# A change to a kernel

A Trainium2 kernel in raw Bass. Each change is traced through the code before it is run; then its result is given, and at the end why.

## The inputs

From the reference program:

~~~python
kernel_name = 'mk_gnn_resnorm_d2_gnn_r8_77a32c'
~~~

The reference program's inputs, by name, type and shape:

~~~text
x: float32 [6250, 128]
src: int32 [200000]
dst: int32 [200000]
edge_attr_128: float32 [200000, 128]
L0_gnn_msg_W1: float32 [384, 128]
L0_gnn_msg_b1: float32 [128]
L0_gnn_msg_W2: float32 [128, 128]
L0_gnn_msg_b2: float32 [128]
L0_gnn_upd_W1: float32 [256, 128]
L0_gnn_upd_b1: float32 [128]
L0_gnn_upd_W2: float32 [128, 128]
L0_gnn_upd_b2: float32 [128]
L0_gnn_ln_gamma: float32 [128]
L0_gnn_ln_beta: float32 [128]
L1_gnn_W1: float32 [256, 128]
L1_gnn_b1: float32 [128]
L1_gnn_W2: float32 [128, 128]
L1_gnn_b2: float32 [128]
~~~

## The kernel

This version passes the check below. Parts that the changes do not touch are left out, as marked.

~~~python
import numpy as np
import concourse.bass as bass
from concourse import mybir
from contextlib import ExitStack
F32, BF16, F16, I32 = mybir.dt.float32, mybir.dt.bfloat16, mybir.dt.float16, mybir.dt.int32
ALU = mybir.AluOpType
ACT = mybir.ActivationFunctionType
AX = mybir.AxisListType
N_NODES, N_EDGES, D = 6250, 200000, 128
P = 128
QT, GQ = 4, 7
GT = QT * GQ
GE = GT * P
GROUPS = -(-N_EDGES // GE)
TILES = GROUPS * GT
QUADS = GROUPS * GQ
EP = TILES * P
NB = -(-N_NODES // P)
NP_ = NB * P
NW = NP_ + P
# ... lines 21 to 33 left out
CQ, RE = 2, 3
CE = CQ * QT * P
UB, LAST_B, FINE = 4, 46, 28
SLACK = 40
# ... lines 38 to 43 stand in the diff
CLEARED = 96
CH = 7
CHUNKS = NB // CH
PARTS = [(0, 13), (13, 25), (25, 37), (37, NB)]
CN = CH * P
HN = CN // 2
# ... lines 50 to 61 left out
def plan_visits(units):
    done, visits, s = [0] * GROUPS, [], 0
    while sum(done) < GROUPS * NB:
        ready = max([hi for lo, hi, s0 in units if s0 + U_LEN <= s], default=0)
        zeroed = max([hi for lo, hi, s0 in units if s0 + 1 <= s], default=0)
# ... lines 67 to 105 left out
    slot, before, offset, pieces, landed, used, late = {}, {}, {}, {}, {}, {}, 0
# ... lines 107 to 127 left out
    at, last = {}, 0
    for s in sorted(VISITS_AT):
        last = max(last, s - (AHEAD if s >= QUADS + AHEAD + LEAD else LEAD), -1 if BEFORE[s] is None else BEFORE[s])
# ... lines 131 to 134 left out
    bank, freed, last = [], [], [None, None]
# ... lines 136 to 156 left out
def bass_gnn_two_layers(nc, x_nm, xT, eT, src_pt, dst_pt, src_row, dst_row, dst_first, dst_last,
                        mW1, mb1, mW2, mb2, uW1, ub1, uW2, ub2, gamma, beta, W1, b1, W2, b2, out,
                        force_general=False):
    def dram(name, shape, dt):
        return nc.dram_tensor(name, shape, dt).ap()
    P_d = dram("P_d", (NP_, D), F32)
# ... lines 163 to 170 left out
    with ExitStack() as top:
        def sem(name, ctx=top):
            return ctx.enter_context(nc.semaphore(name))
        def sb(name, shape, dt=F32, ctx=top):
            return ctx.enter_context(nc.sbuf_tensor(name, shape, dt))
        sumT = sb("sumT", [P, NW])
        deg = sb("deg", [P, NW])
        flag = sb("flag", [1, 1], I32)
        offs = sb("offs", [1, QUADS], I32)
        gbase = sb("gbase", [1, GROUPS], I32)
        ident = sb("ident", [P, P])
# ... lines 182 to 188 left out
        iotaK = [sb(f"iotaK{j}", [P, KR, A2 * w // KR + 2], F16) for j, (w0, w) in enumerate(WIN)]
        wc = sb("wc", [P, D])
        eps_col = sb("eps_col", [P, 1])
        biases = [sb(f"bias{k}", [BK, D], BF16) for k in range(3)]
        rdeg_in = sem("rdeg_in")
        w1, w2, b1_sb, b2bc = sb("l1_w1", [P, 2, D]), sb("l1_w2", [P, D]), sb("l1_b1", [P, 1]), sb("l1_b2", [P, D])
        l1_in = sem("l1_in")
# ... lines 196 to 209 stand in the diff
            names = locals()
            edges = run_parts(nc, (build_prepare, build_edges), ("", ""), lambda n: sem(n, both), names)
        unused = edges["fast_only"]
        with ExitStack() as ctx:
            build_nodes(nc, ctx, lambda n: unused.pop() if unused else sem(n, ctx), lambda n, s, d=F32: sb(n, s, d, ctx), locals())
def run_parts(nc, builders, prefixes, sem, v):
    parts = []
    for build, prefix in zip(builders, prefixes):
        with ExitStack() as ctx:
            parts.append(build(nc, ctx, sem, lambda n, s, d=F32: ctx.enter_context(nc.sbuf_tensor(prefix + n, s, d)), v))
# ... lines 220 to 242 left out
def build_prepare(nc, ctx, sem, sb, v):
    P_d, Q_d, rel_d = v["P_d"], v["Q_d"], v["rel_d"]
    pid_i, pid, ident, identb, iota = v["pid_i"], v["pid"], v["ident"], v["identb"], v["iota"]
    flag, offs, gbase, pidq = v["flag"], v["offs"], v["gbase"], v["pidq"]
    zrow, onesb = v["zrow"], v["onesb"]
# ... lines 248 to 278 stand in the diff
    st_q = [sem(f"st_q{i}") for i in range(QR)]
    zeroed = sem("zeroed")
    def sync(sp):
        sp.dma_start(wab[:], v["mW1"][0:2 * D, :].rearrange("(c k) n -> k c n", c=2)).then_inc(w_in, 16)
# ... lines 283 to 294 stand in the diff
            sp.dma_start(v["ub1_sb"][:], v["ub1"].rearrange("(n a) -> n a", a=1)).then_inc(u_in, 16)
        for to, a in ((v["ub2bc"], v["ub2"]), (v["gbc"], v["gamma"]), (v["bbc"], v["beta"])):
            sp.dma_start(to[:], a.partition_broadcast(P)).then_inc(u_in, 16)
        sp.wait_ge(made, 6)
        sp.dma_start(Q_d[NP_:NW, :], zeros[:]).then_inc(st_z, 16)
        for c in range(CHUNKS):
# ... lines 301 to 309 stand in the diff
                sp.wait_ge(rel_ready, 1)
                for k in range(2):
                    sp.dma_start(rel_d.rearrange("(g k c) -> k g c", k=2, c=RC)[k], relR[k * GROUPS:(k + 1) * GROUPS, :]).then_inc(st_r, 16)
            if c == 5:
                sp.wait_ge(st_r, 32)
                for i in range(RE):
                    sp.dma_start(v["rel_c"][i][:], rel_d[i * CE:(i + 1) * CE].partition_broadcast(KQ)).then_inc(v["r_in"][i], 16)
    def gpsimd(pool):
        pool.iota(pid_i[:], [[0, 1]], base=0, channel_multiplier=1).then_inc(made, 1)
        pool.iota(iota[:], [[1, P]], base=0, channel_multiplier=0, allow_small_or_imprecise_dtypes=True).then_inc(made, 1)
        pool.memset(ident[:], 0.0).then_inc(made, 1)
        pool.memset(identb[:], 0.0).then_inc(made, 1)
        pool.memset(zeros[:], 0.0).then_inc(made, 1)
# ... lines 323 to 326 left out
        pool.iota(first_i[:], [[0, 1]], base=0, channel_multiplier=GE * N_NODES // N_EDGES).then_inc(made, 1)
# ... lines 328 to 333 left out
        for t, (w0, w) in zip(iotaK, WIN):
            n = A2 * w // KR
            pool.iota(t[:, :, 0:n], [[n, KR], [1, n]], base=w0, **wide).then_inc(made, 1)
        pool.wait_ge(made, 10)
        for m in (ident, identb):
            pool.affine_select(out=m[:], in_=m[:], compare_op=ALU.not_equal, fill=1.0, base=0,
                               pattern=[[-1, P]], channel_multiplier=1).then_inc(made, 1)
        pool.wait_ge(s_in, 16)
        for c in range(GT):
# ... lines 343 to 385 stand in the diff
                act.dma_start(RB_i[k * GROUPS:(k + 1) * GROUPS, :],
                              firsts[0:TILES].rearrange("(g t) -> g t", t=GT)[:, 0:1]).then_inc(r_in, 16)
        act.dma_start(F_i[:], bass.AP(firsts.tensor, firsts.offset, [[GT, GROUPS], [1, GT + 1]])).then_inc(t_in, 16)
# ... lines 389 to 398 stand in the diff
        def first_part(c):
            act.wait_ge(qf_out, c + 1)
            if c >= QR:
                act.wait_ge(st_q[c % QR], 16 * (c // QR))
            nc.scalar.activation(Qst[c % QR][:, :, 0, :], qf[c % 2][:], ACT.Copy).then_inc(q1_out, 1)
# ... lines 404 to 428 stand in the diff
            n[0] += 1
            ins.then_inc(dv, 1)
            dve.wait_ge(dv, n[0])
        V = nc.vector
# ... lines 433 to 443 stand in the diff
            Fq = q3(F)[:, :, 0:1].broadcast_to([GROUPS, GQ, QT])
            V.tensor_tensor(q3(dF[:]), q3(F), Fq, ALU.subtract)
            link(V.tensor_tensor(q3(dL[:]), q3(L_i[:]), Fq, ALU.subtract))
            for j, (w0, w) in enumerate(WIN):
                V.tensor_scalar(q3(bad[:, 0, :])[:, :, j], q3(dF[:])[:, :, j], float(w0), None, ALU.is_lt)
                V.tensor_scalar(q3(bad[:, 1, :])[:, :, j], q3(dL[:])[:, :, j], float(w0 + w - 1), None, ALU.is_gt)
            last = V.tensor_tensor(bad[:, 2, :], F_i[:, 1:GT + 1], F, ALU.is_le)
            link(last)
            off = q3(F)[:, :, 0]
            V.tensor_tensor(dF[:, 0:GQ], off, F_i[:, 0:1].broadcast_to([GROUPS, GQ]), ALU.subtract)
            dve.wait_ge(made, 6)
            V.tensor_tensor(dF[:, GQ:GQ + 1], F_i[:, 0:1], first_i[0:GROUPS, :], ALU.subtract)
            V.tensor_tensor(dL[:, 1:GQ], off[:, 1:GQ], off[:, 0:GQ - 1], ALU.subtract)
            link(V.tensor_tensor(dL[:, GQ:GQ + 1], L_i[:, GT - 1:GT], F_i[:, 0:1], ALU.subtract))
            V.tensor_scalar(bad[:, 3, 1:GQ], dL[:, 1:GQ], float(W0 - 1), None, ALU.is_gt)
            V.tensor_tensor(dL[:, 2 * GQ:3 * GQ], q3(L_i[:])[:, :, QT - 1], F_i[:, 0:1].broadcast_to([GROUPS, GQ]),
                            ALU.subtract).then_inc(dv, 1)
            n[0] += 1
            dve.wait_ge(dv, n[0])
            for q in range(GQ):
                V.tensor_scalar(bad[:, 5, q:q + 1], dF[:, q:q + 1], float(NLO[q]), None, ALU.is_lt)
                V.tensor_scalar(bad[:, 5, GQ + q:GQ + q + 1], dL[:, 2 * GQ + q:2 * GQ + q + 1], float(NLO[q] + WN - 1), None,
                                ALU.is_gt)
            V.tensor_scalar(bad[:, 4, 0:1], dL[:, GQ:GQ + 1], float(GW - 1), None, ALU.is_gt)
            V.tensor_scalar(bad[:, 4, 3:4], dF[:, GQ:GQ + 1], float(SLACK), None, ALU.is_gt)
# ... lines 469 to 475 stand in the diff
            link(V.tensor_scalar(offs[:], orow[:], 0.0, float(LASTQ), ALU.max, ALU.min))
            V.tensor_scalar(gbase[:], F1[:, :, 0], 0.0, float(NP_ - 1), ALU.max, ALU.min)
        dve.wait_ge(made, 1)
        link(V.tensor_scalar(pid_i[:], pid_i[:], 171.0, None, ALU.mult))
        link(V.tensor_scalar(pid_i[:], pid_i[:], 9, None, ALU.arith_shift_right))
# ... lines 481 to 497 stand in the diff
                dve.wait_ge(q1_out, c + 1)
                if c >= 2:
                    dve.wait_ge(q3_out, c - 1)
                V.tensor_tensor(qr[c % 2][:], qf[c % 2][:], Qst[c % QR][:, :, 0, :], ALU.subtract).then_inc(r_out, 1)
            if i >= 2:
# ... lines 503 to 518 stand in the diff
        for i in range(PR):
            eng.wait_ge(st_p[i], 16 * len(range(i, CHUNKS, PR)))
    def banks_read(eng):
        eng.wait_ge(weights_ready, 1)
# ... lines 523 to 529 stand in the diff
    iotaL, iotaN, iotaK = v["iotaL"], v["iotaN"], v["iotaK"]
    sumT, deg, eps_col, biases, u_in = v["sumT"], v["deg"], v["eps_col"], v["biases"], v["u_in"]
    gath, src_i, g_in = v["gath"], v["src_i"], v["g_in"]
    eT_c, rel_c, wab = v["eT_c"], v["rel_c"], v["wab"]
    u1a, wagg, bagg, u2, ub1, ub2bc, gbc, bbc = (v[n] for n in ("u1a", "wagg", "bagg", "u2", "ub1_sb", "ub2bc", "gbc", "bbc"))
    ps_pre = [ctx.enter_context(nc.psum_tensor(f"ps_pre{k}", [P, QT * D], F32)) for k in range(2)]
    ps_cnt = ctx.enter_context(nc.psum_tensor("ps_cnt", [P, 2, 512], F32))
    ps_sum = ctx.enter_context(nc.psum_tensor("ps_sum", [P, 512], F32))
    ps_l1 = [ctx.enter_context(nc.psum_tensor(f"ps_l1{k}", [P, 512], F32)) for k in range(2)]
# ... lines 539 to 546 left out
    with ExitStack() as shared:
        gen = general_path(nc, shared, lambda n: next(either), lambda n, s, d=F32: shared.enter_context(nc.sbuf_tensor(n, s, d)),
# ... lines 549 to 565 left out
    first_i = [v["first_i0"], sb("first_i1", [P, GT], I32)]
# ... lines 567 to 570 left out
    blk_i, low_i = sb("blk_i", [P, GT], I32), sb("low_i", [P, GT], I32)
# ... lines 572 to 578 left out
    pre = [sb(f"pre{k}", [P, QT * D]) for k in range(2)]
# ... lines 580 to 585 left out
    xT_l = [gath[:, i, :] for i in range(GQ)] + [xT_u]
    x_l = [t[:, UB * D:2 * UB * D] for t in eT_c] + [t[:].rearrange("p t n -> p (t n)") for t in h] + [
        hT_u, z_u[:].rearrange("p j n -> p (j n)"), xT1_u]
    hT_l, z_l = pre, [t[:, 0:UB * D] for t in eT_c]
    ps_h, ps_y = ps_pre, [ps_cnt[:, k, :] for k in range(2)]
# ... lines 591 to 597 stand in the diff
    turn_mm, turned = v["turn_mm"], v["turned"]
    nodes = sem("nodes")
# ... lines 600 to 602 left out
    pre_add, silu, cnt_copy = sem("pre_add"), sem("silu"), sem("cnt_copy")
    carried = sem("carried")
    changed = sem("sums_changed")
    dv = sem("key_parts")
# ... lines 607 to 623 left out
        lo, hi = LAST_UNITS[w]
        return slice(lo * P, hi * P), hi - lo
# ... lines 626 to 631 stand in the diff
            sp.dma_start(Qw[g % 2][:, 0, :], bass.AP(first.tensor, first.offset, [[D, KQ], [1, D]])).then_inc(q_in[g % 2], 16)
            sp.dma_start(Qw[g % 2][:, 1:GQ, :], bass.AP(rest.tensor, rest.offset, [[D, KQ], [3 * D * (NLO[2] - NLO[1]), GQ - 1],
# ... lines 634 to 640 stand in the diff
        def load_visits(s):
            r = SLOT[s]
            if BEFORE[s] is not None:
                sp.wait_ge(l1_mm, VISITS_AT[BEFORE[s]][-1] + 1)
            if r >= RA:
                sp.wait_ge(cnt_mm, NQ)
            if r >= RA + 2:
                sp.wait_ge(c_out[(r - RA - 2) // 3], 16 * len(PARTS) * (GROUPS // 2))
# ... lines 649 to 692 left out
        def fast():
            load_q(0)
            load_ids(1)
            v["table_stored"](sp)
            for s in range(ENDQ):
                g, q = divmod(s, GQ)
                if q == 1 and 1 <= g < GROUPS - 1:
                    sp.wait_ge(sum_mm, g * GQ)
                    load_ids(g + 1)
                unit_loads(s)
                unit_degrees(s)
# ... lines 704 to 709 stand in the diff
            sp.wait_ge(dg_io, 64 * len(UNITS))
            for r in range(RZ):
                sp.wait_ge(l_out[r], 16 * len(range(r, len(LAST_UNITS), RZ)))
        def general(sp):
            for i in range(RE):
                sp.wait_ge(r_in[i], 16)
# ... lines 716 to 723 stand in the diff
        def load_last(w):
            cols, n = last_columns(w)
            r = w % RL
            if w == 0:
                pool.wait_ge(pre_add, NQ)
                pool.wait_ge(sum_mm, NQ)
            u = next(u for u, (b0, b1, s0) in enumerate(UNITS) if LAST_UNITS[w][1] <= b1)
# ... lines 731 to 736 left out
                pool.wait_ge(l_z, w - RL + 1)
            pool.dma_start(xT_l[r][:, 0:n * P], v["x1T_d"][:, cols]).then_inc(l_xT_in[r], 16)
# ... lines 739 to 755 stand in the diff
                cols, n = last_columns(w)
                pool.wait_ge(changed, CHANGE["visit", LAST_VISIT[w]])
                pool.wait_ge(dg_io, 64 * (1 + next(u for u, (b0, b1, s0) in enumerate(UNITS) if LAST_UNITS[w][1] <= b1)))
# ... lines 759 to 772 stand in the diff
            Fq = first_i[k][:].rearrange("p (q t) -> p q t", t=QT)[:, :, 0:1].broadcast_to([P, GQ, QT])
# ... lines 774 to 781 stand in the diff
            for j, (w0, w) in enumerate(WIN):
# ... lines 783 to 788 stand in the diff
        def expand(s):
            c, o = s // CQ, (s % CQ) * QT * P
            if s % CQ == 0:
                dve.wait_ge(r_in[c % RE], 16 * (c // RE + 1))
            if s >= 2:
                dve.wait_ge(pre_mm, s - 1)
            V.tensor_scalar(nodeE[s % 2][:], rel_c[c % RE][:, o:o + QT * P], pidq[0:KQ, s % GQ:s % GQ + 1], None, ALU.is_equal).then_inc(nodes, 1)
# ... lines 796 to 805 left out
        def add(s):
            g, q = divmod(s, GQ)
            dve.wait_ge(pre_mm, s + 1)
            if s >= 2:
                dve.wait_ge(silu, s - 1)
# ... lines 811 to 818 stand in the diff
            if g >= 1:
                dve.wait_ge(changed, CHANGE["sums", g] - 1)
            V.tensor_tensor(sumT[:, bass.ds(base, P)], ps_sum[:, 0:P], sumT[:, bass.ds(base, P)], ALU.add)
            V.tensor_tensor(deg[0:1, bass.ds(base, P)], ps_sum[0:1, P:2 * P], deg[0:1, bass.ds(base, P)],
                            ALU.add).then_inc(changed, 1)
# ... lines 824 to 835 left out
        def add_visits(s):
# ... lines 837 to 839 left out
            for i, base in zip(ids, bases):
                dve.wait_ge(changed, CHANGE["visit", i] - 1)
                V.tensor_tensor(sumT[:, bass.ds(base, GW)], l1_part(i), sumT[:, bass.ds(base, GW)],
                                ALU.add).then_inc(changed, 1)
# ... lines 844 to 862 left out
        def link(ins):
            parts[0] += 1
            ins.then_inc(u_dv, 1)
            dve.wait_ge(u_dv, parts[0])
# ... lines 867 to 955 left out
        def fast():
# ... lines 957 to 962 left out
            for s in range(ENDQ):
# ... lines 964 to 978 left out
                if g + 1 < GROUPS and q == 2:
                    make_keys(g + 1)
                if g + 1 < GROUPS and q == 5:
# ... lines 982 to 988 stand in the diff
        T = nc.tensor
        def turn(s):
            pe.wait_ge(g_in[s], 16 * QT)
            if s >= 2:
                pe.wait_ge(turned, s - 1)
            for t in range(QT):
                last = T.matmul(ps_l1[s % 2][:, t * P:(t + 1) * P], gath[:, s, t * D:(t + 1) * D], ident[:], is_transpose=True,
                                start=True, stop=True)
            last.then_inc(turn_mm, 1)
        def products(s):
            g, q = divmod(s, GQ)
# ... lines 1000 to 1008 stand in the diff
                pe.wait_ge(pre_add, s - 1)
            for t in range(QT):
                e0 = ((s % CQ) * QT + t) * P
                o = ps_pre[x][:, t * D:(t + 1) * D]
# ... lines 1013 to 1018 stand in the diff
            g, q = divmod(s, GQ)
            x = s % 2
# ... lines 1021 to 1023 left out
            for b in range(2):
                o = ps_cnt[:, b, 0:AB * W0].rearrange("p (a d) -> p a d", d=W0)
                for j, (w0, w) in enumerate(WIN):
# ... lines 1027 to 1104 left out
        def last_step(w, k):
            if k == 0:
# ... lines 1107 to 1118 left out
                T.matmul(o, w1[:, 1, :], sumT[:, cols], start=False, stop=True).then_inc(l_hidden, 1)
# ... lines 1120 to 1131 left out
        def fast():
            products(0)
            count(0)
            for s in range(ENDQ):
# ... lines 1136 to 1142 left out
                for w, k in LAST_AT.get(s, ()):
                    last_step(w, k)
                if s < NQ:
# ... lines 1146 to 1152 stand in the diff
        def copy_counts(s, off, off_next):
            g, q = divmod(s, GQ)
            k, x = g % 2, s % 2
# ... lines 1156 to 1158 left out
            A.activation(counts[k][:].rearrange("p (b a) d -> p b a d", b=2)[:, :, :, bass.ds(off, W0)],
                         ps_cnt[:, :, 0:AB * W0].rearrange("p b (a d) -> p b a d", d=W0),
                         ACT.Copy).then_inc(cnt_copy, 1)
            if q < GQ - 1 and s + 1 < NQ:
                act.wait_ge(cnt_copy, s + 1)
                A.activation(carry[1 - x][:].unsqueeze(2), counts[k][:, :, bass.ds(off_next, 1)],
                             ACT.Copy).then_inc(carried, 1)
        def turn(s):
            act.wait_ge(turn_mm, s + 1)
            A.activation(gath[:, s, :], ps_l1[s % 2][:], ACT.Copy).then_inc(turned, 1)
        def load_chunk_of(s):
            c = s // CQ + RE
            if s % CQ == CQ - 1 and c < QUADS // CQ and s < NQ:
                act.wait_ge(nodes, s + 1)
                act.dma_start(rel_c[c % RE][:], v["rel_d"][c * CE:(c + 1) * CE].partition_broadcast(KQ)).then_inc(r_in[c % RE], 16)
                act.wait_ge(pre_mm, s + 1)
                act.dma_start(eT_c[c % RE][:], v["eT"][:, c * CE:(c + 1) * CE]).then_inc(e_in[c % RE], 16)
        def store(g, part):
            lo, hi = PARTS[part]
            act.wait_ge(cnt_copy, min(g * GQ + GQ, NQ))
# ... lines 1179 to 1265 left out
        def fast():
# ... lines 1267 to 1269 left out
            for s in range(ENDQ):
                if s < NQ:
# ... lines 1272 to 1274 left out
                    if s % GQ < GQ - 1 and s + 1 < NQ:
# ... lines 1276 to 1280 left out
                if 1 <= s % GQ <= len(PARTS) and 1 <= s // GQ <= GROUPS:
                    store(s // GQ - 1, s % GQ - 1)
# ... lines 1283 to 1294 stand in the diff
        return
# ... lines 1296 to 1301 stand in the diff
    L = f"{layer}"
    src_c, dst_c = sb("g_src" + L, [P, 1], I32), sb("g_dst" + L, [P, 1], I32)
    dst_r = sb("g_dst_r" + L, [P, P], I32)
    same = sb("g_same" + L, [P, P])
    before = sb("g_before" + L, [P, P])
    tmp = sb("g_tmp" + L, [P, P])
    dup = sb("g_dup" + L, [P, 1])
    row_to = sb("g_row_to" + L, [P, 1], I32)
# ... lines 1310 to 1320 left out
    turn, done = sem("g_turn" + L), sem("g_done" + L)
    DVE_STEPS = 7
    def sync(sp):
# ... lines 1324 to 1328 left out
        sp.wait_ge(zr, 16 * (NW // P + layer))
        with sp.Fori(0, TILES) as t:
            sp.wait_ge(done, t + 1)
# ... lines 1332 to 1341 left out
    def gpsimd(pool):
# ... lines 1343 to 1348 left out
        table = v["P_d"] if layer == 0 else v["x1_d"]
# ... lines 1350 to 1369 left out
        V = nc.vector
# ... lines 1371 to 1373 left out
            def link(ins):
                k[0] += 1
                ins.then_inc(vm, 1)
                dve.wait_ge(vm, DVE_STEPS * t + k[0])
# ... lines 1378 to 1411 left out
    def tensor(pe):
        T = nc.tensor
        with pe.Fori(0, TILES) as t:
            if layer == 0:
                pe.wait_ge(ld["e"], 16 * (t + 1))
                T.matmul(ps_a[:, 0:D], e_buf[:, 0:P], wc[:], start=True, stop=True).then_inc(pm, 1)
# ... lines 1418 to 1422 left out
        with pe.Fori(0, NB) as b:
            pe.wait_ge(bk, 16 * (b + 1))
            T.matmul(ps_a[:, 0:P], back[:, 0:D], ident[:], is_transpose=True, start=True, stop=True)
            T.matmul(ps_a[0:1, P:2 * P], back[:, D:SW], ident[:], start=True, stop=True).then_inc(pm, 1)
            pe.wait_ge(bc, b + 2)
    return dict(sync=sync, gpsimd=gpsimd, vector=vector, scalar=scalar, tensor=tensor, bc=bc)
def build_nodes(nc, ctx, sem, sb, v):
# ... lines 1430 to 1433 left out
    for build, prefix in ((update_0, "u0_"), (sums_1, ""), (update_1, "")):
        with ExitStack() as part:
            parts.append(build(nc, part, sem, lambda n, s, d=F32: part.enter_context(nc.sbuf_tensor(prefix + n, s, d)), v))
            v = {**v, **parts[-1]}
    def program(name, eng):
# ... lines 1439 to 1445 stand in the diff
            program("sync", sp)
        @block.tensor
# ... lines 1448 to 1470 left out
        last = V.bn_stats(st[:, j % CH, :], z[:, j, :])
    link(last)
    for j in range(c * CH, (c + 1) * CH):
        last = V.bn_aggr(mv[:, j, :], st[:, j % CH, :])
# ... lines 1475 to 1480 left out
def update_0(nc, ctx, sem, sb, v):
    sumT, deg, ident = v["sumT"], v["deg"], v["ident"]
    x1, x1T = v["x1"], v["x1T"]
    u1a, wagg, bagg, u2, ub1, ub2bc, gbc, bbc = (v[n] for n in ("u1a", "wagg", "bagg", "u2", "ub1_sb", "ub2bc", "gbc", "bbc"))
# ... lines 1485 to 1504 left out
    stat1, x_norm, t_mm, t_cp, dv, dg_ready = (sem(f"u0_{n}") for n in ("stat1", "x_norm", "t_mm", "t_cp", "dv", "dg_ready"))
# ... lines 1506 to 1524 left out
    def transpose(pe, c):
# ... lines 1526 to 1529 left out
        for j in range(CH):
            last = T.matmul(ps_t[:, j // 4, (j % 4) * D:(j % 4 + 1) * D], x1[:, c * CH + j, :], ident[:],
                            is_transpose=True, start=True, stop=True)
# ... lines 1533 to 1605 left out
        V = nc.vector
        n = [0]
        def link(ins):
            n[0] += 1
            ins.then_inc(dv, 1)
            dve.wait_ge(dv, n[0])
# ... lines 1612 to 1645 left out
def sums_1(nc, ctx, sem, sb, v):
    ps = [ctx.enter_context(nc.psum_tensor(f"ps_n{i}", [P, 512], F32)) for i in range(2)]
    gen = general_path(nc, ctx, sem, sb, v, 1, None, ps[0], ps[1])
    def settled(eng):
        for done in (v["x_norm"], v["t_cp"]):
# ... lines 1651 to 1673 left out
def update_1(nc, ctx, sem, sb, v):
    sumT, rdeg = v["sumT"], v["deg"]
# ... lines 1676 to 1683 left out
    dv, scaled, h_mm, h_act, y_mm, z_add, var_ok, sd_ok, stat, normed, stored = (
        sem(f"u1_{n}") for n in ("dv", "scaled", "h_mm", "h_act", "y_mm", "z_add", "var_ok", "sd_ok", "stat", "normed",
                                 "stored"))
# ... lines 1687 to 1744 left out
        V = nc.vector
        n = [0]
        def link(ins):
            n[0] += 1
            ins.then_inc(dv, 1)
            dve.wait_ge(dv, n[0])
# ... lines 1751 to 1768 left out
def kernel(x, src, dst, edge_attr_128, L0_gnn_msg_W1, L0_gnn_msg_b1, L0_gnn_msg_W2, L0_gnn_msg_b2, L0_gnn_upd_W1,
# ... lines 1770 to 1777 left out
    eT = np.zeros((D, EP), e.dtype)
# ... lines 1779 to 1800 left out
~~~

## The check

Each version is built for the chip and then run in the instruction-level simulator with its race detector on. The run must end, and the outputs must be finite and agree with the reference within bounds. A version can fail by a data race, a semaphore race, a deadlock, NaN or inf, wrong values, a read of memory that it has not written, or a refusal by the build. The simulator fills memory that was never written with NaN and refuses most reads of bytes that still belong to an earlier tile.

## Change 1, to the kernel above

~~~diff
--- before.py
+++ after.py
@@ -38,6 +38,7 @@
 U_LEN = 9
 VB, RA, RT, LEAD, AHEAD = 14, 4, 12, 4, 10
 RL, RZ = 8, 3
+GS, RS = 9, 3
 NQ = -(-(-(-N_EDGES // P)) // QT)
 FULL = -(-N_EDGES // P)
 LASTQ = P - W0
@@ -196,14 +197,15 @@
         u1a, wagg, bagg, u2 = sb("u1a", [P, D]), sb("wagg", [P, D]), sb("bagg", [1, D]), sb("u2", [P, D])
         ub1_sb, ub2bc, gbc, bbc = sb("ub1_sb", [P, 1]), sb("ub2bc", [P, D]), sb("gbc", [P, D]), sb("bbc", [P, D])
         with ExitStack() as both:
-            gath = sb("gath", [P, GQ, QT * D], F32, both)
-            src_i = [sb(f"src_i{k}", [P, GT], I32, both) for k in range(2)]
+            gath = sb("gath", [P, GS, QT * D], F32, both)
+            src_i = [sb(f"src_i{k}", [P, GT], I32, both) for k in range(RS)]
             eT_c = [sb(f"eT_c{i}", [P, CE], F32, both) for i in range(RE)]
             rel_c = [sb(f"rel_c{i}", [KQ, CE], BF16, both) for i in range(RE)]
             r_in = [sem(f"r_in{i}", both) for i in range(RE)]
             wab = sb("wab", [P, 2, D], F32, both)
             dst_i0, first_i0 = sb("dst_i0", [P, GT], I32, both), sb("first_i0", [P, GT], I32, both)
-            g_in = [sem(f"g_in{q}") for q in range(GQ)]
+            g_in = [sem(f"g_in{r}") for r in range(GS)]
+            src1_in = sem("src1_in")
             turn_mm, turned = sem("turn_mm"), sem("turned")
             e_in = [sem(f"e_in{i}") for i in range(RE)]
             i_in = [sem(f"i_in{k}") for k in range(2)]
@@ -248,31 +250,33 @@
     iotaL, iotaN, iotaK = v["iotaL"], v["iotaN"], v["iotaK"]
     wab = v["wab"]
     xT_sb = sb("xT_sb", [P, NP_])
-    PR, QR = 4, 4
+    PR, QR, GAP = 4, 4, 700
     Pst = [sb(f"Pst{i}", [P, CH, D]) for i in range(PR)]
-    mw2, mw2T, u1b, mb2c = sb("mw2", [P, D]), sb("mw2T", [P, D]), sb("u1b", [P, D]), sb("mb2c", [P, 1])
+    mb2c, bad1, ones_col = sb("mb2c", [P, 1]), sb("bad1", [P, 2]), sb("ones_col", [P, 1])
+    RP, RC = 2 * GROUPS, GE // 2
+    first_i, RB_i = sb("first_i", [P, 1], I32), sb("RB_i", [RP, 1], I32)
+    sb("gap0", [P, 1])
+    Qst = [sb(f"Qst{i}", [P, CH, 3, D], BF16) for i in range(2)]
+    mw2, mw2T, u1b = sb("mw2", [P, D]), sb("mw2T", [P, D]), sb("u1b", [P, D])
     b1bc = sb("b1bc", [P, D])
-    RP, RC = 2 * GROUPS, GE // 2
-    R_i, RB_i, relR = sb("R_i", [RP, RC + 1], I32), sb("RB_i", [RP, 1], I32), sb("relR", [RP, RC], BF16)
+    R_i, relR = sb("R_i", [RP, RC + 1], I32), sb("relR", [RP, RC], BF16)
     falls = sb("falls", [RP, RC], BF16)
     F_i, L_i = sb("F_i", [GROUPS, GT + 1], I32), sb("L_i", [GROUPS, GT], I32)
     F1_i = sb("F1_i", [1, TILES], I32)
     dF, dL = sb("dF", [GROUPS, GT]), sb("dL", [GROUPS, GT])
     bad = sb("bad", [GROUPS, 6, GT])
-    bad1 = sb("bad1", [P, 2])
-    ones_col = sb("ones_col", [P, 1])
-    first_i = sb("first_i", [P, 1], I32)
     orow = sb("orow", [1, QUADS])
     qf = [sb(f"qf{i}", [P, CH, D]) for i in range(2)]
     qr = [sb(f"qr{i}", [P, CH, D]) for i in range(2)]
-    Qst = [sb(f"Qst{i}", [P, CH, 3, D], BF16) for i in range(QR)]
+    sb("gap1", [P, GAP])
+    Qst += [sb(f"Qst{i}", [P, CH, 3, D], BF16) for i in range(2, QR)]
     zeros = sb("zeros", [P, 3 * D], BF16)
-    ps_p, ps_q = ([ctx.enter_context(nc.psum_tensor(f"ps_{n}{i}", [P, 8, D], F32)) for i in range(2)] for n in "pq")
+    ps_pq = [ctx.enter_context(nc.psum_tensor(f"ps_pq{i}", [P, 8, 2 * D], F32)) for i in range(2)]
     w_in, b_in, t_in, r_in, s_in = sem("w_in"), sem("b_in"), sem("t_in"), sem("rows_in"), sem("s_in")
     u_in, wt, flag_ready, weights_ready = sem("u_in"), sem("wt"), sem("flag_ready"), sem("weights_ready")
     x_in = [sem(f"x_in{i}") for i in range(CHUNKS)]
-    made, dv, p_mm, q_mm, p_out, q1_out, q2_out, r_out, q3_out, qf_out = (
-        sem(n) for n in ("made", "dv", "p_mm", "q_mm", "p_out", "q1_out", "q2_out", "r_out", "q3_out", "qf_out"))
+    made, dv, pq_mm, p_out, q1_out, q2_out, r_out, q3_out, qf_out = (
+        sem(n) for n in ("made", "dv", "pq_mm", "p_out", "q1_out", "q2_out", "r_out", "q3_out", "qf_out"))
     rel_ready, bad_ready, bad_sum, st_z, st_r = (
         sem(n) for n in ("rel_ready", "bad_ready", "bad_sum", "st_z", "st_r"))
     st_p = [sem(f"st_p{i}") for i in range(PR)]
@@ -283,12 +287,11 @@
         sp.dma_start(b1bc[:], v["mb1"].partition_broadcast(P)).then_inc(b_in, 16)
         for c in range(CHUNKS):
             sp.dma_start(xT_sb[:, c * CN:(c + 1) * CN], v["xT"][:, c * CN:(c + 1) * CN]).then_inc(x_in[c], 16)
-        sp.dma_start(v["wc"][:], v["mW1"][2 * D:3 * D, :]).then_inc(u_in, 16)
         rows = v["dst_row"]
         for k in range(2):
             sp.dma_start(R_i[k * GROUPS:(k + 1) * GROUPS, :],
                          bass.AP(rows.tensor, rows.offset + k * RC, [[GE, GROUPS], [1, RC + 1]])).then_inc(r_in, 16)
-        for to, a in ((mw2, v["mW2"]), (v["u1a"], v["uW1"][0:D, :]), (u1b, v["uW1"][D:2 * D, :]), (v["u2"], v["uW2"])):
+        for to, a in ((v["wc"], v["mW1"][2 * D:3 * D, :]), (mw2, v["mW2"]), (v["u1a"], v["uW1"][0:D, :]), (u1b, v["uW1"][D:2 * D, :]), (v["u2"], v["uW2"])):
             sp.dma_start(to[:], a).then_inc(u_in, 16)
         with nc.allow_non_contiguous_dma(reason="one word for each partition"):
             sp.dma_start(mb2c[:], v["mb2"].rearrange("(n a) -> n a", a=1)).then_inc(u_in, 16)
@@ -301,9 +304,10 @@
             sp.wait_ge(q3_out, c + 1)
             sp.dma_start(Q_d[c * CN:(c + 1) * CN, :].rearrange("(p j) n -> p j n", j=CH),
                          Qst[c % QR][:].rearrange("p j t n -> p j (t n)")).then_inc(st_q[c % QR], 16)
+            if c in (1, 3, 6):
+                i = (1, 3, 6).index(c)
+                sp.dma_start(v["eT_c"][i][:], v["eT"][:, i * CE:(i + 1) * CE]).then_inc(v["e_in"][i], 16)
             if c == 1:
-                for i in range(RE):
-                    sp.dma_start(v["eT_c"][i][:], v["eT"][:, i * CE:(i + 1) * CE]).then_inc(v["e_in"][i], 16)
                 sp.dma_start(v["dst_i0"][:], v["dst_pt"][:, 0:GT]).then_inc(v["i_in"][0], 16)
                 sp.dma_start(v["first_i0"][:], v["dst_first"][0:GT].partition_broadcast(P)).then_inc(v["i_in"][0], 16)
             if c == 3:
@@ -343,43 +347,47 @@
             q, t = divmod(c, QT)
             pool.indirect_dma_start(v["gath"][:, q, t * D:(t + 1) * D], None, v["x_nm"],
                                     bass.IndirectOffsetOnAxis(ap=v["src_i"][0][:, c:c + 1], axis=0)).then_inc(v["g_in"][q], 16)
+        pool.wait_ge(v["src1_in"], 16)
+        table_stored(pool)
+        for c in range((GS - GQ) * QT):
+            q, t = divmod(c, QT)
+            pool.indirect_dma_start(v["gath"][:, GQ + q, t * D:(t + 1) * D], None, P_d,
+                                    bass.IndirectOffsetOnAxis(ap=v["src_i"][1][:, c:c + 1], axis=0)).then_inc(v["g_in"][GQ + q], 16)
     def tensor(pe):
         pe.wait_ge(w_in, 16)
-        def table(c, half):
-            ps, done, free = ((ps_p, p_mm, p_out), (ps_q, q_mm, qf_out))[half]
+        for c in range(CHUNKS):
             pe.wait_ge(x_in[c], 16)
             if c >= 2:
-                pe.wait_ge(free, c - 1)
+                pe.wait_ge(p_out, c - 1)
+                pe.wait_ge(qf_out, c - 1)
             for j in range(CH):
                 nodes = xT_sb[:, c * CN:(c + 1) * CN].rearrange("k (p j) -> k j p", j=CH)[:, j, :]
-                last = nc.tensor.matmul(ps[c % 2][:, j, :], nodes, wab[:, half, :], start=True, stop=True)
-            last.then_inc(done, 1)
-        for c in range(CHUNKS):
-            table(c, 1)
+                last = nc.tensor.matmul(ps_pq[c % 2][:, j, :], nodes, wab[:].rearrange("k c n -> k (c n)"), start=True, stop=True)
+            last.then_inc(pq_mm, 1)
         pe.wait_ge(u_in, 160)
         pe.wait_ge(made, 12)
-        for c in range(CHUNKS):
-            table(c, 0)
-            if c == 0:
+        pe.wait_ge(p_out, CHUNKS - 1)
+        pe.wait_ge(qf_out, CHUNKS - 1)
+        nc.tensor.matmul(ps_pq[1][:, 0, 0:D], mw2[:], ident[:], is_transpose=True, start=True, stop=True).then_inc(wt, 1)
+        for s in (1, 0):
+            if s == 0:
+                pe.wait_ge(p_out, CHUNKS)
                 pe.wait_ge(qf_out, CHUNKS)
-                nc.tensor.matmul(ps_q[1][:, 0, :], mw2[:], ident[:], is_transpose=True, start=True, stop=True).then_inc(wt, 1)
-            if c == 2:
-                pe.wait_ge(wt, 2)
-                nc.tensor.matmul(ps_q[1][:, 1, :], mw2T[:], u1b[:], start=True, stop=True)
-                nc.tensor.matmul(ps_q[1][0:1, 2, :], mb2c[:], u1b[:], start=True, stop=True).then_inc(wt, 1)
-            if c == 5:
-                pe.wait_ge(bad_ready, 1)
-                for k in range(2):
-                    last = nc.tensor.matmul(ps_q[0][0:1, 0, 0:1], bad1[:, k:k + 1], ones_col[:], start=(k == 0), stop=(k == 1))
-                last.then_inc(bad_sum, 1)
-                for s in range(2):
-                    pe.wait_ge(v["g_in"][s], 16 * QT)
-                    for t in range(QT):
-                        last = nc.tensor.matmul(ps_q[s][:, QT + t, :], v["gath"][:, s, t * D:(t + 1) * D], ident[:],
-                                                is_transpose=True, start=True, stop=True)
-                    last.then_inc(v["turn_mm"], 1)
+            pe.wait_ge(v["g_in"][s], 16 * QT)
+            for t in range(QT):
+                last = nc.tensor.matmul(ps_pq[s][:, 4 + t // 2, t % 2 * D:(t % 2 + 1) * D], v["gath"][:, s, t * D:(t + 1) * D], ident[:],
+                                        is_transpose=True, start=True, stop=True)
+            last.then_inc(v["turn_mm"], 1)
+        pe.wait_ge(wt, 2)
+        nc.tensor.matmul(ps_pq[1][:, 2, 0:D], mw2T[:], u1b[:], start=True, stop=True)
+        nc.tensor.matmul(ps_pq[1][0:1, 2, D:2 * D], mb2c[:], u1b[:], start=True, stop=True).then_inc(wt, 1)
+        pe.wait_ge(bad_ready, 1)
+        for k in range(2):
+            last = nc.tensor.matmul(ps_pq[0][0:1, 0, 0:1], bad1[:, k:k + 1], ones_col[:], start=(k == 0), stop=(k == 1))
+        last.then_inc(bad_sum, 1)
     def scalar(act):
         act.dma_start(v["src_i"][0][:], v["src_pt"][:, 0:GT]).then_inc(s_in, 16)
+        act.dma_start(v["src_i"][1][:], v["src_pt"][:, GT:2 * GT]).then_inc(v["src1_in"], 16)
         firsts, lasts = v["dst_first"], v["dst_last"]
         with nc.allow_non_contiguous_dma(reason="one word for each group"):
             for k in range(2):
@@ -389,10 +397,10 @@
         act.dma_start(L_i[:], lasts.rearrange("(g t) -> g t", t=GT)).then_inc(t_in, 16)
         act.dma_start(F1_i[:], firsts[0:TILES].rearrange("(a t) -> a t", a=1)).then_inc(t_in, 16)
         def copy_p(c):
-            act.wait_ge(p_mm, c + 1)
+            act.wait_ge(pq_mm, c + 1)
             if c >= PR:
                 act.wait_ge(st_p[c % PR], 16 * (c // PR))
-            nc.scalar.activation(Pst[c % PR][:], ps_p[c % 2][:, 0:CH, :], ACT.Copy).then_inc(p_out, 1)
+            nc.scalar.activation(Pst[c % PR][:], ps_pq[c % 2][:, 0:CH, 0:D], ACT.Copy).then_inc(p_out, 1)
             act.wait_ge(p_out, c + 1)
             act.dma_start(P_d[c * CN:(c + 1) * CN, :].rearrange("(p j) n -> p j n", j=CH),
                           Pst[c % PR][:]).then_inc(st_p[c % PR], 16)
@@ -404,25 +412,23 @@
         def second_part(c):
             act.wait_ge(r_out, c + 1)
             nc.scalar.activation(Qst[c % QR][:, :, 1, :], qr[c % 2][:], ACT.Copy).then_inc(q2_out, 1)
+        act.wait_ge(made, 5)
+        nc.scalar.activation(v["sumT"][:].rearrange("p (a n) -> p a n", n=P), zeros[:, 0:P].unsqueeze(1).broadcast_to([P, NW // P, P]),
+                             ACT.Copy).then_inc(zeroed, 1)
         for c in range(CHUNKS + 1):
             if c < CHUNKS:
+                copy_p(c)
                 first_part(c)
             if c >= 1:
                 second_part(c - 1)
-        for c in range(CHUNKS):
-            copy_p(c)
-            if c == 0:
-                act.wait_ge(wt, 1)
-                nc.scalar.activation(mw2T[:], ps_q[1][:, 0, :], ACT.Copy).then_inc(wt, 1)
-            if c == 2:
-                act.wait_ge(wt, 3)
-                nc.scalar.activation(v["wagg"][:], ps_q[1][:, 1, :], ACT.Copy)
-                nc.scalar.activation(v["bagg"][:], ps_q[1][0:1, 2, :], ACT.Copy).then_inc(weights_ready, 1)
-            if c == 5:
-                for s in range(2):
-                    act.wait_ge(v["turn_mm"], s + 1)
-                    nc.scalar.activation(v["gath"][:, s, :], ps_q[s][:, QT:2 * QT, :].rearrange("p j n -> p (j n)"),
-                                         ACT.Copy).then_inc(v["turned"], 1)
+        act.wait_ge(wt, 1)
+        nc.scalar.activation(mw2T[:], ps_pq[1][:, 0, 0:D], ACT.Copy).then_inc(wt, 1)
+        for k, s in enumerate((1, 0)):
+            act.wait_ge(v["turn_mm"], k + 1)
+            nc.scalar.activation(v["gath"][:, s, :], ps_pq[s][:, 4:6, :].rearrange("p j n -> p (j n)"), ACT.Copy).then_inc(v["turned"], 1)
+        act.wait_ge(wt, 3)
+        nc.scalar.activation(v["wagg"][:], ps_pq[1][:, 2, 0:D], ACT.Copy)
+        nc.scalar.activation(v["bagg"][:], ps_pq[1][0:1, 2, D:2 * D], ACT.Copy).then_inc(weights_ready, 1)
     def vector(dve):
         n = [0]
         def link(ins):
@@ -433,11 +439,12 @@
         def relative_rows():
             dve.wait_ge(r_in, 64)
             V.tensor_tensor(relR[:], R_i[:, 0:RC], RB_i[:, 0:1].broadcast_to([RP, RC]), ALU.subtract).then_inc(rel_ready, 1)
+        def orders():
+            link(V.tensor_tensor(falls[:], R_i[:, 0:RC], R_i[:, 1:RC + 1], ALU.is_gt))
+            V.reduce_sum(bad1[0:RP, 0:1], falls[:], AX.X).then_inc(bad_ready, 1)
         def checks():
             link(V.memset(bad1[:], 0.0))
             V.memset(bad[:], 0.0)
-            link(V.tensor_tensor(falls[:], R_i[:, 0:RC], R_i[:, 1:RC + 1], ALU.is_gt))
-            V.reduce_sum(bad1[0:RP, 0:1], falls[:], AX.X)
             dve.wait_ge(t_in, 48)
             F = F_i[:, 0:GT]
             q3 = lambda t: t.rearrange("p (q t) -> p q t", t=QT)
@@ -469,7 +476,7 @@
             V.tensor_scalar(bad[:, 4, 4:5], dF[:, GQ:GQ + 1], float(-SLACK), None, ALU.is_lt)
             V.tensor_scalar(bad[:, 4, 1:2], dF[:, GQ - 1:GQ], float(LASTQ), None, ALU.is_gt)
             link(V.tensor_scalar(bad[:, 4, 2:3], dF[:, GQ - 1:GQ], float(CLEARED - W0), None, ALU.is_lt))
-            V.reduce_sum(bad1[0:GROUPS, 1:2], bad[:].rearrange("p a t -> p (a t)"), AX.X).then_inc(bad_ready, 1)
+            V.reduce_sum(bad1[0:GROUPS, 1:2], bad[:].rearrange("p a t -> p (a t)"), AX.X)
             F1 = F1_i[:].rearrange("p (g q t) -> p g q t", q=GQ, t=QT)[:, :, :, 0]
             link(V.tensor_tensor(orow[:].rearrange("p (g q) -> p g q", q=GQ), F1,
                                  F1[:, :, 0:1].broadcast_to([1, GROUPS, GQ]), ALU.subtract))
@@ -481,17 +488,19 @@
         link(V.tensor_copy(pid[:], pid_i[:]))
         for q in range(GQ):
             V.tensor_scalar(pidq[:, q:q + 1], pid[:], float(NLO[q]), None, ALU.add)
-        V.memset(v["sumT"][:], 0.0)
+        checks()
         V.memset(v["deg"][0:1, :], 0.0).then_inc(zeroed, 1)
         dve.wait_ge(b_in, 16)
         for i in range(CHUNKS + 2):
             if i == 4:
                 relative_rows()
+            if i == 6:
+                orders()
             if i < CHUNKS:
-                dve.wait_ge(q_mm, i + 1)
+                dve.wait_ge(pq_mm, i + 1)
                 if i >= 2:
                     dve.wait_ge(r_out, i - 1)
-                V.tensor_tensor(qf[i % 2][:], ps_q[i % 2][:, 0:CH, :],
+                V.tensor_tensor(qf[i % 2][:], ps_pq[i % 2][:, 0:CH, D:2 * D],
                                 b1bc[:].unsqueeze(1).broadcast_to([P, CH, D]), ALU.add).then_inc(qf_out, 1)
             if 1 <= i <= CHUNKS:
                 c = i - 1
@@ -503,16 +512,18 @@
                 c = i - 2
                 dve.wait_ge(q2_out, c + 1)
                 V.tensor_tensor(Qst[c % QR][:, :, 2, :], qr[c % 2][:], Qst[c % QR][:, :, 1, :], ALU.subtract).then_inc(q3_out, 1)
-        checks()
         dve.wait_ge(bad_sum, 1)
-        V.tensor_scalar(flag[:], ps_q[0][0:1, 0, 0:1], 1.0, None, ALU.min).then_inc(flag_ready, 1)
+        V.tensor_scalar(flag[:], ps_pq[0][0:1, 0, 0:1], 1.0, None, ALU.min).then_inc(flag_ready, 1)
     def settled(eng):
         eng.wait_ge(made, 12)
-        eng.wait_ge(zeroed, 1)
+        eng.wait_ge(zeroed, 2)
         eng.wait_ge(s_in, 16)
         eng.wait_ge(flag_ready, 1)
         eng.wait_ge(st_z, 16)
         eng.wait_ge(st_r, 32)
+    def chunk_stored(eng, c):
+        eng.wait_ge(st_q[c % QR], 16 * (c // QR + 1))
+    def rows_stored(eng):
         for i in range(QR):
             eng.wait_ge(st_q[i], 16 * len(range(i, CHUNKS, QR)))
     def table_stored(eng):
@@ -523,7 +534,7 @@
         eng.wait_ge(p_out, CHUNKS)
         eng.wait_ge(qf_out, CHUNKS)
     return dict(sync=sync, tensor=tensor, scalar=scalar, gpsimd=gpsimd, vector=vector, settled=settled, table_stored=table_stored,
-                banks_read=banks_read, u_in=u_in)
+                chunk_stored=chunk_stored, rows_stored=rows_stored, banks_read=banks_read, u_in=u_in)
 def build_edges(nc, ctx, sem, sb, v):
     flag, offs, gbase, force_general = v["flag"], v["offs"], v["gbase"], v["force_general"]
     pidq, ident, identb, iota, wc = v["pidq"], v["ident"], v["identb"], v["iota"], v["wc"]
@@ -591,7 +602,7 @@
     w1, w2, b1_sb, b2bc = v["w1"], v["w2"], v["b1_sb"], v["b2bc"]
     zrow, onesb = v["zrow"], v["onesb"]
     e_in, i_in, r_in = v["e_in"], v["i_in"], v["r_in"]
-    s_in = [sem(f"s_in{k}") for k in range(2)]
+    s_in = [sem(f"s_in{k}") for k in range(RS)]
     q_in = [sem(f"q_in{k}") for k in range(2)]
     c_out = [sem(f"c_out{k}") for k in range(2)]
     prepared = sem("prepared")
@@ -626,6 +637,8 @@
     def sync(sp):
         v["settled"](sp)
         def load_q(g):
+            for c in range(0 if g == 0 else min((112 * g + SLACK + 13) // CN + 1, CHUNKS), min((112 * g + SLACK + 125) // CN + 1, CHUNKS)):
+                v["chunk_stored"](sp, c)
             base = sp.value_load(gbase[0:1, g:g + 1], min_val=0, max_val=NP_ - 1)
             first = v["Q_d"][bass.ds(base, WN), :]
             rest = v["Q_d"][bass.ds(base + NLO[1], WN), :]
@@ -634,7 +647,8 @@
                                                                                 [1, D]])).then_inc(q_in[g % 2], 16)
         def load_ids(g):
             k = g % 2
-            sp.dma_start(src_i[k][:], v["src_pt"][:, g * GT:(g + 1) * GT]).then_inc(s_in[k], 16)
+            if g + 1 < GROUPS:
+                sp.dma_start(src_i[(g + 1) % RS][:], v["src_pt"][:, (g + 1) * GT:(g + 2) * GT]).then_inc(s_in[(g + 1) % RS], 16)
             sp.dma_start(dst_i[k][:], v["dst_pt"][:, g * GT:(g + 1) * GT]).then_inc(i_in[k], 16)
             sp.dma_start(first_i[k][:], v["dst_first"][g * GT:(g + 1) * GT].partition_broadcast(P)).then_inc(i_in[k], 16)
             load_q(g)
@@ -704,6 +718,7 @@
                 for visited in LOADS_AT.get(s, ()):
                     load_visits(visited)
                 if s == GQ:
+                    v["rows_stored"](sp)
                     load_weights(nc, sp, v)
             for k in range(2):
                 sp.wait_ge(c_out[k], 16 * len(PARTS) * (GROUPS // 2))
@@ -716,8 +731,10 @@
                 sp.wait_ge(e_in[i], 16)
             sp.wait_ge(i_in[0], 32)
             sp.wait_ge(v["turned"], 2)
+            for r in range(GQ, GS):
+                sp.wait_ge(g_in[r], 16 * QT)
             gen["sync"](sp)
-        fork(sp, flag, fast, general, force_general)
+        fork(sp, flag, fast, v["rows_stored"], general, force_general)
     def gpsimd(pool):
         v["settled"](pool)
         v["table_stored"](pool)
@@ -739,17 +756,17 @@
             pool.dma_start(x_l[r].rearrange("p (j n) -> p j n", n=D)[:, 0:n, :],
                            v["x1_d"][cols, :].rearrange("(j p) n -> p j n", p=P)).then_inc(l_x_in[r], 16)
         def fast():
-            for g in range(1, GROUPS):
-                pool.wait_ge(s_in[g % 2], 16 * ((g + 1) // 2))
-                for q in range(GQ):
-                    pool.wait_ge(pre_add, (g - 1) * GQ + q + 1)
-                    for t in range(QT):
-                        c = q * QT + t
-                        if g * GT + c >= FULL:
-                            continue
-                        pool.indirect_dma_start(
-                            gath[:, q, t * D:(t + 1) * D], None, v["P_d"],
-                            bass.IndirectOffsetOnAxis(ap=src_i[g % 2][:, c:c + 1], axis=0)).then_inc(g_in[q], 16)
+            for s in range(GS, NQ):
+                g, q = divmod(s, GQ)
+                r = s % GS
+                if q == 0:
+                    pool.wait_ge(s_in[g % RS], 16 * (g // RS + (g % RS == 2)))
+                pool.wait_ge(pre_add, s - GS + 1)
+                for t in range(min(QT, FULL - s * QT)):
+                    c = q * QT + t
+                    pool.indirect_dma_start(
+                        gath[:, r, t * D:(t + 1) * D], None, v["P_d"],
+                        bass.IndirectOffsetOnAxis(ap=src_i[g % RS][:, c:c + 1], axis=0)).then_inc(g_in[r], 16)
             for w in range(RL):
                 load_last(w)
             for w in range(len(LAST_UNITS)):
@@ -759,14 +776,16 @@
                 nc.gpsimd.tensor_tensor(sumT[:, cols], sumT[:, cols], deg[:, cols], ALU.mult).then_inc(l_mean, 1)
                 if w >= 2 and w + RL - 2 < len(LAST_UNITS):
                     load_last(w + RL - 2)
-        fork(pool, flag, fast, gen["gpsimd"], force_general)
+        fork(pool, flag, fast, v["rows_stored"], gen["gpsimd"], force_general)
     def vector(dve):
         v["settled"](dve)
         V = nc.vector
         def make_keys(g):
             k = g % 2
-            if g > 0:
-                dve.wait_ge(s_in[k], 16 * ((g + 1) // 2))
+            if g == 1:
+                dve.wait_ge(v["src1_in"], 16)
+            if g > 1:
+                dve.wait_ge(s_in[g % RS], 16 * (g // RS + (g % RS == 2)))
             dve.wait_ge(i_in[k], 32 * (g // 2 + 1))
             D3 = dst_i[k][:]
             Fg = first_i[k][:, 0:1].broadcast_to([P, GT])
@@ -774,8 +793,8 @@
             V.tensor_tensor(rel_g[k][:], D3, Fg, ALU.subtract)
             V.tensor_tensor(rel_q[:].rearrange("p (q t) -> p q t", t=QT), D3.rearrange("p (q t) -> p q t", t=QT),
                             Fq, ALU.subtract)
-            V.tensor_scalar(blk_i[:], src_i[k][:], 7, None, ALU.arith_shift_right)
-            V.tensor_scalar(low_i[:], src_i[k][:], P - 1, None, ALU.bitwise_and).then_inc(dv, 1)
+            V.tensor_scalar(blk_i[:], src_i[g % RS][:], 7, None, ALU.arith_shift_right)
+            V.tensor_scalar(low_i[:], src_i[g % RS][:], P - 1, None, ALU.bitwise_and).then_inc(dv, 1)
             dve.wait_ge(dv, g + 1)
             V.tensor_copy(low[k][:], low_i[:])
             kq, bq, rq = (t[:].rearrange("p (q t) -> p q t", t=QT) for t in (key[k], blk_i, rel_q))
@@ -783,6 +802,8 @@
                 last = V.scalar_tensor_tensor(kq[:, :, j], bq[:, :, j], float(w), rq[:, :, j], ALU.mult, ALU.add)
             last.then_inc(keyed, 1)
         def clear(g):
+            if g == 1:
+                v["rows_stored"](dve)
             if g >= 2:
                 dve.wait_ge(c_out[g % 2], 16 * len(PARTS) * (g // 2))
             V.memset(counts[g % 2][:, :, CLEARED if (g + 1) * GQ <= NQ else 0:P], 0.0).then_inc(prepared, 1)
@@ -811,8 +832,8 @@
             if s < GQ:
                 V.tensor_copy(pre[s % 2][:], ps_pre[s % 2][:]).then_inc(pre_add, 1)
                 return
-            dve.wait_ge(g_in[q], 16 * (QT * g + min(QT, FULL - s * QT)))
-            V.tensor_tensor(pre[s % 2][:], ps_pre[s % 2][:], gath[:, q, :], ALU.add).then_inc(pre_add, 1)
+            dve.wait_ge(g_in[s % GS], 16 * (QT * (s // GS) + min(QT, FULL - s * QT)))
+            V.tensor_tensor(pre[s % 2][:], ps_pre[s % 2][:], gath[:, s % GS, :], ALU.add).then_inc(pre_add, 1)
         def add_sums(g):
             base = dve.value_load(gbase[0:1, g:g + 1], min_val=0, max_val=NP_ - 1)
             dve.wait_ge(sum_mm, min((g + 1) * GQ, NQ))
@@ -982,7 +1003,7 @@
                     clear(g + 1)
                 for w, k in LAST_AT.get(s, ()):
                     last_step(w, k)
-        fork(dve, flag, fast, gen["vector"], force_general)
+        fork(dve, flag, fast, v["rows_stored"], gen["vector"], force_general)
     def tensor(pe):
         v["settled"](pe)
         v["banks_read"](pe)
@@ -1000,9 +1021,6 @@
             c, x = s // CQ, s % 2
             if s % CQ == 0:
                 pe.wait_ge(e_in[c % RE], 16 * (c // RE + 1))
-            if q == 0:
-                pe.wait_ge(q_in[g % 2], 32 * (g // 2 + 1))
-            pe.wait_ge(nodes, s + 1)
             if s < GQ:
                 pe.wait_ge(turned, s + 1)
             if s >= 2:
@@ -1013,6 +1031,10 @@
                 T.matmul(o, eT_c[c % RE][:, e0:e0 + P], wc[:], start=True, stop=False)
                 if s < GQ:
                     T.matmul(o, gath[:, s, t * P:(t + 1) * P], wab[:, 0, :], start=False, stop=False)
+                if t == 0 and q == 0:
+                    pe.wait_ge(q_in[g % 2], 32 * (g // 2 + 1))
+                if t == 0:
+                    pe.wait_ge(nodes, s + 1)
                 last = T.matmul(o, nodeE[x][:, t * P:(t + 1) * P], Qw[g % 2][:, q, :], start=False, stop=True)
             last.then_inc(pre_mm, 1)
         def count(s):
@@ -1146,7 +1168,7 @@
                     sums(s)
                 if s + 1 < NQ:
                     count(s + 1)
-        fork(pe, flag, fast, gen["tensor"], force_general)
+        fork(pe, flag, fast, v["rows_stored"], gen["tensor"], force_general)
     def scalar(act):
         v["settled"](act)
         A = nc.scalar
@@ -1283,12 +1305,12 @@
                 unit_step(s)
                 for w, k in LAST_AT.get(s, ()):
                     last_step(w, k)
-        fork(act, flag, fast, gen["scalar"], force_general)
+        fork(act, flag, fast, v["rows_stored"], gen["scalar"], force_general)
     fast_only = [*s_in, *q_in, *c_out, prepared, nodes, onehots, keyed, far, near, pre_mm, cnt_mm, sum_mm, pre_add, silu, cnt_copy, carried,
                  changed, dv, *a_in, *l_xT_in, *l_x_in, *l_out, l_mean, l_hidden, l_relu, l_y, l_z, l_var, l_sd, l_rs, l_norm,
                  l_dv, dg_io, dg_ready, bias_part, bias_ready]
     return dict(sync=sync, tensor=tensor, scalar=scalar, gpsimd=gpsimd, vector=vector, fast_only=fast_only)
-def fork(eng, flag, fast, general, force_general):
+def fork(eng, flag, fast, ready, general, force_general):
     bad = eng.value_load(flag[0:1, 0:1], min_val=0, max_val=1)
     if force_general is None:
         fast()
@@ -1296,6 +1318,7 @@
     with eng.If(bad == (2 if force_general else 0)):
         fast()
     with eng.Else():
+        ready(eng)
         general(eng)
 def general_path(nc, ctx, sem, sb, v, layer, e_buf, ps_a, ps_b):
     ident, wc, acc_d = v["ident"], v["wc"], v["acc_d"]
@@ -1439,7 +1462,7 @@
         def general(eng):
             for part in parts:
                 part[name](eng)
-        fork(eng, v["flag"], lambda: eng.nop(), general, v["force_general"])
+        fork(eng, v["flag"], lambda: eng.nop(), lambda e: None, general, v["force_general"])
     with nc.Block() as block:
         @block.sync
         def _(sp):
~~~

### Trace

1. The hunks, in order.
 - Constants `GS, RS = 9, 3`.
 - `gath` goes from 7 to 9 slots, `src_i` from 2 to 3, `g_in` to 9, and `src1_in` is new.
 - Prepare's SBUF order changes, with `gap0` and `gap1`. `ps_p`/`ps_q` become `ps_pq`, and `p_mm`/`q_mm` become `pq_mm`.
 - The `wc` load moves, and the `eT_c` loads are spread over c = 1, 3, 6.
 - Pool adds eight gathers from `P_d`. PE computes both halves in one matmul, and its tail is reordered.
 - ACT clears `sumT` and interleaves `copy_p`. DVE splits `checks` and `orders`.
 - `settled` drops the `st_q` waits, which go to `chunk_stored` and `rows_stored`.
 - Edges: `s_in` ring of 3, `load_q` chunk waits, the `load_ids` shift, the gather ring, `make_keys`, `clear`, `add`, PE waits moved inside `products`, and `fork` with `ready`.

2. PSUM shapes. `ps_pq[i]` is [128, 8, 256] fp32, 8 KiB or 4 banks, so the two fill all 8 banks. Row j is 1 KiB, bank j//2. One matmul writes 256 columns, moving operand `wab` [128, 256]. That stays inside one bank and under 512 columns. Each matmul is its own group with start and stop, so sharing a bank with row j+1 loses no sum.

3. Table loop, CHUNKS = 7. At c = 2 PE waits `p_out` ≥ 1 and `qf_out` ≥ 1, so chunk 0 has been read by both engines. At c = 6 it waits 5 and 5, so chunk 4 is read. PE therefore never writes a bank that is being read.

4. Do the two readers collide? ACT reads `ps_pq[c % 2][:, 0:CH, 0:D]` after `pq_mm` ≥ c+1, and DVE reads `[:, 0:CH, D:2 * D]` after the same value. Nothing orders them, and row j puts both halves in one bank. The Trainium skill's page "PSUM — Partial Sum Buffer" says ScalarE-read with VectorE-read on one bank × quadrant raises the collision on the chip. The columns are disjoint and both are reads, so no byte is written. Whether the simulator's detector counts two reads as a bank conflict is not shown. This stays open as the main risk.

5. PE tail. The waits for 6 and 6 show chunks 0 to 5 read, so `ps_pq[1]` (chunk 5) is free for the mw2 transpose in bank 0. The s = 1 transposes go to rows 4 and 5, bank 2. Before s = 0, `p_out` and `qf_out` ≥ 7 free `ps_pq[0]`. ACT reads bank 0 of `ps_pq[1]` while PE writes its bank 2: separate. Row 2 (bank 1) comes after `wt` ≥ 2. The bad sum is in bank 0 of `ps_pq[0]`, while ACT may still read bank 2 there. DVE reads it after `bad_sum`. No write meets a read in one bank.

6. Counts of the tail. `wt` goes 1 (PE), 2 (ACT), 3 (PE), with ACT waiting 1 and 3. `turn_mm` 1 is slot 1 and 2 is slot 0, and ACT takes (1, 0) with k+1, which agrees. But `products(0)` waits only `turned` ≥ 1, which slot 1's copy meets. Can PE read slot 0 too early? `banks_read` waits `weights_ready`, set by ACT after both turn copies. ScalarE's queue is strict FIFO, and the same ordering already covers `wagg` before `bagg`. The later wait closes it.

7. Progress of the three engines. ACT c = 4 needs `st_q[0]` ≥ 16, from sync after `q3_out` ≥ 1, which needs `q2_out` 1, issued by ACT at c = 1. DVE i = 6 needs `pq_mm` 7, PE needs `qf_out` 5 before chunk 6, given at i = 4. `second_part(6)` runs at c = 7. Sync at c = 3 waits `rel_ready`, done at i = 4 before q3 of chunk 3 at i = 5. No circle.

8. `checks` now runs early. It waits `t_in` 48 from three DMAs at the head of ACT's queue, and `made` 6. Its memset of `bad1` is linked before the later sums. `orders` does not wait `r_in` itself, but `relative_rows` at i = 4 waited `r_in` 64. `bad_ready` is on the last DVE write, after the column 1 sum. Both columns are set before PE's read.

9. Clearing. `zeros` is [128, 384] bf16 and its memset is the fifth increment of `made`; ACT waits 5. The broadcast is [128, 50, 128], matching NW = 6400. `zeroed` gets one from ACT and one from DVE, and `settled` waits 2, the sum. No order is needed between them.

10. `u_in`: wc, mw2, u1a, u1b, u2, mb2c, ub1 and three broadcasts are 10 × 16 = 160, as PE waits. eT_c indices are 0, 1, 2, each with its own `e_in`.

11. Gather ring. Prepare fills s = 7 and 8 from `src_i[1]` columns 0 to 7, after `src1_in` and all `st_p`. Fast starts at s = 9, slot 0, waiting `pre_add` ≥ 1, after products(0) read it. Middle: s = 18 waits 10, so add(9) is done. Last: s = 390, slot 3, three gathers. `add` waits 16·(4·43+3), and slot 3 had 43 earlier full turns. Each slot has only one turn in flight.

12. Index ring. `load_ids(1)` loads group 2 into slot 2. At s = 7g+1, `load_ids(g+1)` loads group g+2 over group g−1, after `sum_mm` ≥ 7g. For g = 2 this is group 4 into slot 1, with group 1's gathers consumed. Counts: g = 2 gives 1, g = 3 gives 1, g = 4 gives 1, g = 5 gives 2. At g = 55 (slot 1) it is 18: groups 4, 7, ..., 55 are 18 loads. Pool's s = 9 to 13 use group 1, already waited through `src1_in`. DVE waits it at g == 1.

13. `load_q` reads before all of Q is stored. g = 0 waits chunk 0 (165 // 896 + 1 = 1). g = 7: 837 // 896 + 1 = 1 to 949 // 896 + 1 = 2, so chunk 1. The lower bound repeats the previous upper bound, since 112(g−1)+165 = 112g+53. The flag check bounds the base by SLACK. NLO and WN stand in left-out lines, so the 125 reach is unverified. `st_q[0]` ≥ 16 can only be chunk 0, as chunk 4's slot is rewritten after it. The general branch waits `rows_stored`.

14. Do edge buffers overwrite a `Qst` still being stored? `run_parts` closes prepare's tensors before edges' are allocated, so they share addresses. `clear(1)` and `load_weights` wait `rows_stored`, and the gaps move `Qst`. Which edge tensors lie there is left out. `Pst` keeps its relative place. The overlap cannot be decided from the printed lines.

15. PE waits inside `products` come before the first use of `nodeE` and `Qw`, at t = 0. Later t follow in order. For q > 0 the window was already waited for. The accumulation stays contiguous.

16. Weighing: no certain fault is found in counts, rings or progress. The riskiest access is the pair of reads in step 4, with no closing line, then the `Qst` overlay in step 14, closed only in part by `rows_stored` in `clear(1)`. The new early table read is closed by `chunk_stored`. A pass is forecast, with a data race or bank conflict the likeliest alternative.

Verdict before the run: it passes the check (chance of passing: 62 in 100).

### Result

The version failed with a data race.

~~~text
PsumBankConflict: PSUM bank conflict (core 0): DVE READ(ps_pq0) and the earlier Activation READ(ps_pq0) both use PSUM bank 0, partitions 0-31, and nothing orders them: the earlier instruction is Activation instruction #9 and engine DVE is only synchronized with Activation instructions through #0.
Prior Instruction I-23206 : ACT Activation wait:S[pq_mm]>=1 out=[dt.float32@Pst0_set:[[896, 128], [1, 896]]] in=[dt.float32@ps_pq0_set:[[2048, 128], [256, 7], [1, 128]], 0, 1, 0] func=ActivationFunctionType.Copy  update:S[p_out]++1
Current Instruction I-41390 : DVE TensorTensor wait:S[pq_mm]>=1 out=[dt.float32@qf0_set:[[896, 128], [1, 896]]] in=[dt.float32@ps_pq0_set+128:[[2048, 128], [256, 7], [1, 128]], dt.float32@b1bc_set:[[128, 128], [0, 7], [1, 128]]] op=AluOpType.add  update:S[qf_out]++1
~~~

## Trying a fix

Step 4 found this: `copy_p(0)` (Activation instruction #9) and the DVE add at `i == 0` both wait only `pq_mm` ≥ 1 and read bank 0 of `ps_pq0`. With both halves in one bank, a repair must order the two readers for every chunk; a DVE wait on `p_out` does.

~~~diff
--- before.py
+++ after.py
@@ -499,4 +499,5 @@
             if i < CHUNKS:
                 dve.wait_ge(pq_mm, i + 1)
+                dve.wait_ge(p_out, i + 1)
                 if i >= 2:
                     dve.wait_ge(r_out, i - 1)
~~~

The add of chunk i now starts after `copy_p(i)` has read. PE already waits on both readers before it refills a buffer. No circle arises: `copy_p(i)` follows `first_part(i - 1)` and `second_part(i - 2)`, which need DVE results of iteration i - 1 or earlier. Nothing is allocated. The remaining risk is a fault hidden so far, above all the overlay of edge tensors on `Qst` and the reach of `load_q`, which rest on left-out lines. Chance of passing: 77 in 100.

The patched version passed the check.

The run confirms that `dve.wait_ge(p_out, i + 1)` closes the reported conflict and that no second fault shows in the simulator; the patched version was not run on a chip. The patch cures the fault. It gives up the overlap of the two reads of one chunk: the DVE add now follows the ACT copy, and from chunk 4 on also the `st_p` wait in front of that copy. The risks forecast for `Qst` and `load_q` rested on left-out lines, and no fault came from them.

## Why change 1 failed

The PSUM page of the Trainium skill decides the case: two engines may not be in one bank × quadrant at once, reads against reads included. It measures colliding readers as mostly getting wrong data, so the results on a chip can be wrong; how far these streams overlap there was not measured. Before the change the halves lay in separate tensors, `ps_p` and `ps_q`, so these reads never shared a bank.

The trace in hindsight. Step 4 found the pair, the shared bank and the missing order, and then left open whether the detector counts two reads. The rule it cited includes them, and the result shows that the detector reports them. That the columns are disjoint does not help. Step 16 should have called the fault certain: the wait on `pq_mm` has the same value in both engines at every chunk.

Step 3 answered only whether PE writes a bank being read, while the conflict is between the readers. Step 5 counts banks within each tensor, which is sound because each tensor occupies four whole banks. Step 14's overlap is not the reported fault. The patched version leaves those lines as they are and passed, which does not settle the chip.

To carry over. When a change merges two PSUM tensors into one and two engines use its halves, count the bytes per row to see which banks they share, and look for semaphore waits, direct or through other engines, that order the two accesses, whether they read or write. Disjoint columns in one bank × quadrant still conflict, even read against read.
